# A change to a kernel

A Trainium2 kernel in Tile for eight cores. Each change is traced through the code before it is run; then its result is given, and at the end why.

## The inputs

From the reference program:

~~~python
kernel_name = 'mk_conv_preact_d1_conv_nchw768_r2_e411df'
_drawn_inputs = setup_float32
def setup_float32(seed: int=0):
    np.random.seed(seed)
    _w = jnp.asarray
    def _rec_inputs():
        import jax
        import jax.numpy as jnp
        _gk = jax.random.key(0)
        x = -0.0002221 + 1 * jax.random.normal(jax.random.fold_in(_gk, 1), (32, 384, 32, 32), jnp.float32)
        return x
    x = _rec_inputs()
    def _L0_conv_setup():
        import jax, jax.numpy as jnp
        import numpy as np
        DIM = 384
        HEADS = 12
        B, C, H, W = (32, DIM, 32, 32)
        key = jax.random.key(0)
        k1, k2, k3, k4 = jax.random.split(key, 4)
        x = jax.random.normal(k1, (B, C, H, W), dtype=jnp.float32)
        scale = 1.0 / np.sqrt(DIM)
        qkv_w = jax.random.normal(k2, (DIM, DIM), dtype=jnp.float32) * scale
        temp = jnp.ones((HEADS, 1), dtype=jnp.float32)
        out_w = jax.random.normal(k3, (DIM, DIM), dtype=jnp.float32) * scale
        out_b = jax.random.normal(k4, (DIM,), dtype=jnp.float32) * 0.01
        return {'x': x, 'qkv_w': qkv_w, 'temp': temp, 'out_w': out_w, 'out_b': out_b}
    _L0_conv_all = _L0_conv_setup()
    _L0_conv_in = {k: v for k, v in _L0_conv_all.items() if k in ('qkv_w', 'temp', 'out_w', 'out_b')}
    del _L0_conv_all
    return {'x': x, 'L0_conv_qkv_w': _L0_conv_in['qkv_w'], 'L0_conv_temp': _L0_conv_in['temp'], 'L0_conv_out_w': _L0_conv_in['out_w'], 'L0_conv_out_b': _L0_conv_in['out_b']}
def setup_float32(seed=0):
    import zlib
    import numpy as np
    out = dict(_drawn_inputs(seed))
    spreads = {'L0_conv_temp': (1.0, 0.6)}
    factors = {'L0_conv_out_b': 6.263}
    for name, (base, spread) in spreads.items():
        noise = np.random.default_rng([zlib.crc32(name.encode()), seed]).standard_normal(out[name].shape)
        drawn = base * np.exp(spread * noise) if base else spread * noise
        out[name] = jnp.asarray(drawn.astype(out[name].dtype))
    for name, factor in factors.items():
        out[name] = (out[name] * factor).astype(out[name].dtype)
    return out
def setup_inputs():
    return {k: jnp.asarray(v).astype(jnp.bfloat16) for k, v in setup_float32(0).items()}
~~~

## The kernel

This version passes the check below.

~~~python
from contextlib import ExitStack
from concourse import mybir
from concourse.libnrt import PhysicalAddress, get_dma_mask_from_physical, logical_to_physical_core_id
BF = mybir.dt.bfloat16
F32 = mybir.dt.float32
I32 = mybir.dt.int32
ET = mybir.EngineType
ALU = mybir.AluOpType
ACTF = mybir.ActivationFunctionType
AX = mybir.AxisListType
NB = 4
NLAND = 2
NWARM = 4
NPRE = 2
SEM = {}
FREE = 0
PIECES = [[(0, 1), (1, 3)], [(0, 2), (2, 3)]]
SEM = {}
FREE = 0
def pieces(b, u, s):
    if u:
        return [(0, 2), (2, 3)] if b + 1 < NB else [(0, 3)]
    return [(0, 1), (1, 3)] if s == 0 or b + 1 < NB else [(0, 3)]
def sender(s, u, k0):
    if (u, k0) == (1, 2):
        return min(s, 1)
    return min(s, 2) if (u, k0) == (0, 0) else s
for _b in range(NB):
    for _s in range(7):
        for _u in range(2):
            for _k, _ in PIECES[_u]:
                _g = sender(_s, _u, _k)
                if _g < _s:
                    SEM[_b, _s, _u, _k] = SEM[_b, _g, _u, _k]
                elif _b >= NLAND:
                    SEM[_b, _s, _u, _k] = SEM[_b - NLAND, _s, _u, _k]
                else:
                    SEM[_b, _s, _u, _k] = FREE
                    FREE += 1
def input_shard_spec():
    return {"x": (("core_a", "core_b", "hbm"), None, None, None)}
def _route(src, dst, node):
    return PhysicalAddress.from_phys(dst, node_id=node), get_dma_mask_from_physical(src, dst)
def kernel(tc, ins, outs):
    nc = tc.nc
    V, A, T, P = nc.vector, nc.scalar, nc.tensor, nc.gpsimd
    out = outs[0]
    o4 = out.rearrange("b (p k) (u v) w -> b u p k (v w)", k=3, u=2)
    x = ins["x"].rearrange("b (p k) h w -> b p k (h w)", k=3)
    with ExitStack() as es:
        cp = es.enter_context(tc.sbuf_pool(name="const", bufs=1))
        sb = es.enter_context(tc.sbuf_pool(name="sb", bufs=2))
        s1 = es.enter_context(tc.sbuf_pool(name="s1", bufs=1))
        ps = es.enter_context(tc.psum_pool(name="ps", bufs=1))
        def big(tag="e"):
            return ps.tile([128, 512], F32, tag=tag, name=tag, bufs=3)
        def small(shape, dt):
            return ps.tile(shape, dt, tag="sm", name="sm", bufs=2)
        xt = [cp.tile([128, 3, 1024], BF, name=f"x{b}") for b in range(NB)]
        land = [[cp.tile([128, 2, 1536], BF, name=f"land{r}_{s}") for s in range(7)] for r in range(NLAND)]
        qn = cp.tile([128, 3, 384], BF, name="qn")
        on = cp.tile([128, 3, 384], BF, name="on")
        tb = cp.tile([128, 12], BF, name="tb")
        bb = cp.tile([128, 3], BF, name="bb")
        for k in range(3):
            for u in range(2):
                nc.sync.dma_start(out=xt[0][:, k, u * 512:u * 512 + 512], in_=x[0, :, k, u * 512:u * 512 + 512])
        nc.sync.dma_start(out=qn[:], in_=ins["L0_conv_qkv_w"].rearrange("(j p) c -> p j c", p=128))
        nc.sync.dma_start(out=on[:], in_=ins["L0_conv_out_w"].rearrange("(p k) c -> p k c", k=3))
        nc.sync.dma_start(out=tb[:], in_=ins["L0_conv_temp"].rearrange("h o -> (h o)").partition_broadcast(128))
        nc.sync.dma_start(out=bb[:], in_=ins["L0_conv_out_b"].rearrange("(p k) -> p k", k=3))
        for b in range(1, NB):
            nc.sync.dma_start(out=xt[b][:], in_=x[b])
        ident = cp.tile([128, 128], BF, name="ident")
        G = cp.tile([128, 128], F32, name="G")
        G32 = cp.tile([128, 32], BF, name="G32")
        nth = cp.tile([128, 1], F32, name="nth")
        Ga = cp.tile([128, 128], F32, name="Ga")
        msk = cp.tile([128, 3, 12], F32, name="msk")
        msk2 = cp.tile([128, 2, 12], F32, name="msk2")
        E = cp.tile([128, 384], BF, name="E")
        ones = cp.tile([128, 128], BF, name="ones")
        wrm = cp.tile([128, 512], BF, name="wrm")
        eps5 = cp.tile([128, 2], F32, name="eps5")
        eps8 = cp.tile([128, 24], F32, name="eps8")
        zero = cp.tile([1, 128], BF, name="zero")
        mhalf = cp.tile([128, 1], F32, name="mhalf")
        scr = cp.tile([128, 1], F32, name="scr")
        piTs = [cp.tile([128, 1024], BF, name=f"piT{i}") for i in range(2)]
        V.memset(wrm[:].bitcast(F32), 0.5)
        V.memset(scr[:], 1.0)
        V.memset(eps5[:, 0:1], 0.0)
        V.memset(eps5[:, 1:2], 1e-5)
        V.memset(eps8[:], 1e-8)
        V.memset(mhalf[:], -0.5)
        V.memset(nth[:], 1.0 / 12288.0)
        V.memset(ones[:], 1.0)
        V.memset(zero[:], 0.0)
        for t in piTs:
            V.memset(t[:].bitcast(F32), 0.0)
        def band(t, pattern, mult, width):
            P.affine_select(out=t, in_=t, compare_op=ALU.is_ge, fill=0.0, base=0, pattern=pattern, channel_multiplier=mult)
            P.affine_select(out=t, in_=t, compare_op=ALU.is_ge, fill=0.0, base=width - 1,
                            pattern=[[-s, n] for s, n in pattern], channel_multiplier=-mult)
        P.memset(G32[:], 1.0)
        band(G32[:], [[-4, 32]], 1, 4)
        P.memset(ident[:], 1.0)
        band(ident[:], [[-1, 128]], 1, 1)
        P.memset(G[:], 0.25)
        band(G[:].rearrange("p (g f) -> p g f", f=4), [[-4, 32], [0, 4]], 1, 4)
        P.tensor_scalar(out=Ga[:], in0=G[:], scalar1=1.0 / 3072.0, scalar2=None, op0=ALU.mult)
        P.memset(msk[:], 1.0)
        band(msk[:], [[128, 3], [-32, 12]], 1, 32)
        def late_consts():
            P.memset(msk2[:], 1.0)
            band(msk2[:].rearrange("p a (j h) -> p (a j) h", h=4), [[0, 6], [-32, 4]], 1, 32)
            P.memset(E[:], 1.0)
            band(E[:], [[1, 384]], -32, 32)
        bias = cp.tile([128, 3], F32, name="bias")
        maskt = cp.tile([128, 3, 12], F32, name="maskt")
        w1T = cp.tile([128, 3, 384], BF, name="w1T")
        w2T = cp.tile([128, 3, 3, 128], BF, name="w2T")
        cc = es.enter_context(tc.collective(replica_groups=[list(range(8))],
                                            shared_outs=[t[:] for lr in land for t in lr],
                                            sems=FREE + NB - NLAND))
        def warm(n, width=512):
            if n:
                pd = big()
                for _ in range(n):
                    T.matmul(pd[:, :width], lhsT=wrm[:, :128], rhs=wrm[:, :width], start=True, stop=True)
        def bn(b, st, pieces, lo, hi):
            for n in range(lo, hi):
                k, a, e = pieces[n]
                V.bn_stats(out=st[:, n], in_=xt[b][:, k, a:e])
        FULL = [(k, u * 512, u * 512 + 512) for k in range(3) for u in range(2)]
        def fold(b, st, pg):
            mv = sb.tile([128, 2], F32, name="mv")
            nm = sb.tile([128, 1], F32, name="nm")
            ve = sb.tile([128, 1], F32, name="ve")
            rs = sb.tile([128, 1], F32, name="rs")
            mh = sb.tile([128, 2], BF, name="mh")
            gs = sb.tile([128, 2], F32, name="gs")
            wp = sb.tile([128, 3, 384], BF, name="wp")
            def aggr():
                V.bn_aggr(out=mv[:], in_=st[:])
            def ex2():
                V.scalar_tensor_tensor(out=mv[:, 1:2], in0=mv[:, 0:1], scalar=mv[:, 0:1], in1=mv[:, 1:2],
                                       op0=ALU.mult, op1=ALU.add)
            def group():
                T.matmul(pg[:], lhsT=G[:], rhs=eps5[:], start=True, stop=False)
                T.matmul(pg[:], lhsT=G[:], rhs=mv[:], start=False, stop=True)
            def evac():
                V.tensor_scalar(out=nm[:], in0=pg[:, 0:1], scalar1=pg[:, 0:1], scalar2=-1.0, op0=ALU.mult, op1=ALU.mult)
            def msq():
                V.tensor_copy(gs[:], pg[:])
            def var():
                V.tensor_scalar(out=ve[:], in0=nm[:], scalar1=(gs if b == 1 else pg)[:, 1:2], scalar2=1e-5, op0=ALU.add, op1=ALU.max)
                P.tensor_tensor(out=rs[:], in0=ve[:], in1=mhalf[:], op=ALU.pow)
            def mhi():
                V.tensor_copy(mh[:, 0:1], gs[:, 0:1])
            def mlo():
                V.tensor_tensor(out=mh[:, 1:2], in0=gs[:, 0:1], in1=mh[:, 0:1], op=ALU.subtract)
            def scale():
                for k in range(3):
                    (P if b == 1 else V).tensor_scalar(out=wp[:, k], in0=w1T[:, k], scalar1=rs[:], scalar2=None, op0=ALU.mult)
            return (wp, mh), [aggr, ex2, group, evac, msq, var, mhi, mlo, scale]
        def stats0():
            xb = xt[0]
            pg = small([128, 2], F32)
            px = small([128, 32], F32)
            late_consts()
            sa = sb.tile([128, 6], F32, name="sa")
            se2 = sb.tile([128, 1], F32, name="se2")
            S4 = sb.tile([128, 32, 4], F32, name="S4")
            ja = s1.tile([128, 512], BF, name="ja")
            jv = s1.tile([128, 512], BF, name="jv")
            for n, (k, a, e) in enumerate(FULL):
                for t in range(a, e, 128):
                    T.matmul(px[:], lhsT=xb[:, k, t:t + 128], rhs=G32[:], start=(n == 0 and t == a), stop=(n == 5 and t + 128 == e))
                if n < 5:
                    warm(1, 256)
                if n % 2:
                    A.activation(out=ja[:], in_=xb[:, k, a:e], func=ACTF.Square, accum_out=sa[:, n:n + 1])
                else:
                    V.scalar_tensor_tensor(out=jv[:], in0=xb[:, k, a:e], scalar=1.0, in1=xb[:, k, a:e], op0=ALU.mult,
                                           op1=ALU.mult, accum_out=sa[:, n:n + 1])
            V.tensor_copy(S4[:], px[:].unsqueeze(2).to_broadcast([128, 32, 4]))
            T.matmul(pg[:], lhsT=G[:], rhs=eps5[:], start=True, stop=False)
            V.tensor_reduce(out=se2[:], in_=sa[:], axis=AX.X, op=ALU.add)
            def w1tr(k):
                pt = big("em"[k % 2])[:].bitcast(BF)
                for j in range(3):
                    T.transpose(pt[:, j * 128:(j + 1) * 128], qn[:, j, k:384:3], ident[:])
                A.copy(w1T[:, k], pt[:, :384])
            T.matmul(pg[:, 0:1], lhsT=S4[:].rearrange("p g f -> p (g f)"), rhs=nth[:], start=False, stop=False)
            T.matmul(pg[:, 1:2], lhsT=Ga[:], rhs=se2[:], start=False, stop=True)
            w1tr(0)
            w1tr(1)
            w1tr(2)
            res, steps = fold(0, None, pg)
            for f in steps[3:]:
                f()
            V.tensor_copy(bias[:], bb[:])
            V.tensor_copy(maskt[:, 0], tb[:])
            for j in (2, 1, 0):
                V.tensor_tensor(out=maskt[:, j], in0=msk[:, j], in1=maskt[:, 0], op=ALU.mult)
            for j in range(3):
                pt = big("em"[j % 2])[:].bitcast(BF)
                for k in range(3):
                    T.transpose(pt[:, k * 128:(k + 1) * 128], on[:, k, j * 128:(j + 1) * 128], ident[:])
                A.mul(w2T[:, j].rearrange("p k m -> p (k m)"), pt[:, :384], -1.0)
            warm(NPRE)
            return res
        def sample(b, wp, mh, fill, more):
            xb = xt[b]
            if more:
                st1 = sb.tile([128, 6, 6], F32, name="st")
            nbn = iter(range(6))
            def stat(n=1):
                for _ in range(n if more else 0):
                    i = next(nbn)
                    bn(b + 1, st1, FULL, i, i + 1)
            w = sb.tile([128, 3, 1024], BF, name="w")
            wq = sb.tile([128, 3, 1024], BF, name="wq")
            wqT = sb.tile([128, 3, 8, 128], BF, name="wqT")
            nrm = sb.tile([128, 3, 2], F32, name="nrm")
            inv = sb.tile([128, 3], F32, name="inv")
            Bm = sb.tile([128, 3, 12], BF, name="Bm")
            nb = sb.tile([128, 3], F32, name="nb")
            pws, pts = {}, {}
            half = [slice(0, 512), slice(512, 1024)]
            def mm(j, u, ks=(0, 1, 2)):
                if 0 in ks:
                    pws[j, u] = big("em"[u])
                pw = pws[j, u]
                for k in ks:
                    T.matmul(pw[:], lhsT=wp[:, k, j * 128:(j + 1) * 128], rhs=xb[:, k, half[u]], start=(k == 0), stop=(k == 2))
            def sq(j, u):
                A.activation(out=wq[:, j, half[u]], in_=pws[j, u][:], func=ACTF.Square, bias=nb[:, j:j + 1],
                             accum_out=nrm[:, j, u:u + 1])
            def cpw(j, u, eng):
                if eng is not A:
                    eng.tensor_scalar(out=w[:, j, half[u]], in0=pws[j, u][:], scalar1=nb[:, j:j + 1], scalar2=None, op0=ALU.add)
                else:
                    A.activation(out=w[:, j, half[u]], in_=pws[j, u][:], func=ACTF.Identity, bias=nb[:, j:j + 1])
            def nadd(js):
                V.tensor_tensor(out=inv[:, js], in0=nrm[:, js, 0], in1=nrm[:, js, 1], op=ALU.add)
            def nmax(js):
                V.tensor_scalar(out=inv[:, js], in0=inv[:, js], scalar1=1e-24, scalar2=None, op0=ALU.max)
            def nboth(j):
                V.tensor_scalar(out=inv[:, j:j + 1], in0=nrm[:, j, 0:1], scalar1=nrm[:, j, 1:2], scalar2=1e-24,
                                op0=ALU.add, op1=ALU.max)
            def nrec(js):
                V.reciprocal(inv[:, js], inv[:, js])
            def nmask(js):
                n = js.stop - js.start
                V.tensor_tensor(out=Bm[:, js], in0=maskt[:, js], in1=inv[:, js].unsqueeze(2).to_broadcast([128, n, 12]),
                                op=ALU.mult)
            def tr(j):
                pt = pts[j] = big("eme"[j])[:].bitcast(BF)
                for t in range(8):
                    T.transpose(pt[:, t * 128:(t + 1) * 128], wq[:, j, t * 128:(t + 1) * 128], ident[:])
            def trc(j, eng, lo=0, hi=1024):
                o = wqT[:, j].rearrange("p t m -> p (t m)")[:, lo:hi]
                if eng is A:
                    A.copy(o, pts[j][:, lo:hi])
                else:
                    V.tensor_copy(o, pts[j][:, lo:hi])
            mm(0, 0, (0, 1))
            pb = small([128, 3, 2], F32)
            for j in range(3):
                for k in range(3):
                    T.matmul(pb[:, j], lhsT=wp[:, k, j * 128:(j + 1) * 128], rhs=mh[:], start=(k == 0), stop=(k == 2))
            mm(0, 0, (2,))
            V.tensor_reduce(out=nb[:], in_=pb[:], axis=AX.X, op=ALU.add, negate=True)
            for j, u in ((0, 1), (1, 0), (1, 1), (2, 0), (2, 1)):
                mm(j, u)
            for j in range(3):
                for u in range(2):
                    sq(j, u)
            js01, js2 = slice(0, 2), slice(2, 3)
            pss = small([128, 8, 12], F32)
            res = steps = None
            def step(i):
                if more:
                    steps[i]()
            if b:
                stat(2)
                cpw(0, 0, V)
                stat()
                cpw(0, 1, V)
                cpw(1, 0, V)
            else:
                res, steps = fold(1, st1, small([128, 2], F32))
                stat(4)
                cpw(0, 0, V)
                stat()
            nadd(js01)
            nmax(js01)
            nrec(js01)
            nmask(js01)
            if b == 0:
                stat()
            nboth(2)
            if b == 0:
                step(0)
            nrec(js2)
            nmask(js2)
            tr(0)
            if b:
                cpw(1, 1, A)
            else:
                step(1)
                cpw(0, 1, A)
                cpw(1, 0, A)
            cpw(2, 0, A)
            T.matmul(pss[:].rearrange("p t h -> p (t h)"), lhsT=zero[:], rhs=zero[:, :96], start=True, stop=False)
            for j in range(3):
                for t in range(8):
                    T.matmul(pss[:, t], lhsT=wq[:, j, t * 128:(t + 1) * 128], rhs=Bm[:, j], start=False,
                             stop=(j == 2 and t == 7))
            tr(1)
            if b == 0:
                step(2)
            tr(2)
            if b:
                trc(0, V)
            if b == 1:
                warm(1)
            mx = sb.tile([128, 8], F32, name="mx")
            V.tensor_reduce(out=mx[:], in_=pss[:], axis=AX.X, op=ALU.max)
            sc = sb.tile([128, 8, 12], F32, name="sc")
            V.tensor_tensor(out=sc[:], in0=pss[:], in1=mx[:].unsqueeze(2).to_broadcast([128, 8, 12]), op=ALU.subtract)
            A.activation(out=sc[:], in_=sc[:], func=ACTF.Exp)
            if b:
                stat()
            trc(1, A)
            if b:
                trc(2, A)
            else:
                trc(2, A, 0, 512)
            fill(False)
            cpw(2, 1, A)
            if b == 0:
                cpw(1, 1, A)
            fill(True)
            pd = small([128, 2, 12], F32)
            T.matmul(pd[:].rearrange("p a h -> p (a h)"), lhsT=G[:], rhs=eps8[:], start=True, stop=False)
            se = sb.tile([128, 8], F32, name="se")
            V.tensor_reduce(out=se[:], in_=sc[:], axis=AX.X, op=ALU.add)
            if b == 0:
                step(3)
            V.reciprocal(se[:], se[:])
            if b == 0:
                step(4)
            pi = sb.tile([128, 8, 12], BF, name="pi")
            V.tensor_tensor(out=pi[:], in0=sc[:], in1=se[:].unsqueeze(2).to_broadcast([128, 8, 12]), op=ALU.mult)
            piT = piTs[b % 2]
            ptp = small([12, 1024], BF)
            for t in range(8):
                T.transpose(ptp[:, t * 128:(t + 1) * 128], pi[:, t], ident[:])
            if b:
                stat()
            else:
                step(5)
                trc(0, V)
                trc(2, V, 512, 1024)
            V.tensor_copy(piT[0:12, :512], ptp[:, :512])
            if b:
                A.copy(piT[0:12, 512:], ptp[:, 512:])
                stat()
            else:
                V.tensor_copy(piT[0:12, 512:], ptp[:, 512:])
            y = sb.tile([128, 3, 1024], BF, name="y")
            ot = sb.tile([128, 2, 3, 512], BF, name="ot")
            pps, pos, pbs = {}, {}, {}
            pooled = [(1, 0), (1, 1)] if more else []
            def expand(u, j):
                pps[u, j] = big()
                T.matmul(pps[u, j][:], lhsT=E[:, j * 128:(j + 1) * 128], rhs=piT[:, half[u]], start=True, stop=True)
            def resid(u, k):
                pos[u, k] = big("m")
                if (u, k) not in pooled:
                    T.matmul(pos[u, k][:], lhsT=ident[:], rhs=xb[:, k, half[u]], start=True, stop=False)
            def pe(u, j):
                pbs[u, j] = sb.tile([128, 512], BF, tag="pb", name="pb", bufs=4)
                if b:
                    A.mul(pbs[u, j][:], pps[u, j][:], na[:, j:j + 1])
                else:
                    A.copy(pbs[u, j][:], pps[u, j][:])
            def ym(u, j):
                V.tensor_tensor(out=y[:, j, half[u]], in0=w[:, j, half[u]], in1=pbs[u, j][:], op=ALU.mult)
            def yd(u, j):
                V.scalar_tensor_tensor(out=y[:, j, half[u]], in0=pps[u, j][:], scalar=na[:, j:j + 1], in1=w[:, j, half[u]],
                                       op0=ALU.mult, op1=ALU.mult)
            def mm2(u, k, js):
                if u == 1:
                    resid(1, k)
                for j in js:
                    T.matmul(pos[u, k][:], lhsT=ow[:, j, k], rhs=y[:, j, half[u]],
                             start=((u, k) in pooled and j == js[0]), stop=(j == js[-1]))
            def ev(u, k):
                if (u, k) in pooled:
                    tmp = sb.tile([128, 512], BF, tag="tmp", name="tmp", bufs=3)
                    A.activation(out=tmp[:], in_=pos[u, k][:], func=ACTF.Identity, bias=bias[:, k:k + 1])
                    P.tensor_tensor(out=ot[:, u, k], in0=tmp[:], in1=xb[:, k, half[u]], op=ALU.add)
                else:
                    A.activation(out=ot[:, u, k], in_=pos[u, k][:], func=ACTF.Identity, bias=bias[:, k:k + 1])
            for t in range(8):
                T.matmul(pd[:], lhsT=ones[:], rhs=pi[:, t].unsqueeze(1).to_broadcast([128, 2, 12]), start=False, stop=False)
            for j in (0, 1, 2) if b else (1, 0, 2):
                for t in range(8):
                    T.matmul(pd[:, 0, 4 * j:4 * j + 4], lhsT=wqT[:, j, t], rhs=pi[:, t, 4 * j:4 * j + 4],
                             start=False, stop=(j == 2 and t == 7))
            for j in range(3):
                expand(0, j)
            if b:
                for k in range(3):
                    resid(0, k)
            else:
                for j in range(3):
                    pe(0, j)
                for k in range(2):
                    resid(0, k)
                    expand(1, k)
            dm = sb.tile([128, 2, 3, 4], F32, name="dm")
            ds = sb.tile([128, 2, 3], F32, name="ds")
            na = sb.tile([128, 3], F32, name="na")
            if b and more:
                res, steps = fold(b + 1, st1, small([128, 2], F32))
            V.tensor_tensor(out=dm[:].rearrange("p a j h -> p a (j h)"), in0=pd[:], in1=msk2[:], op=ALU.mult)
            if b:
                step(0)
            V.tensor_reduce(out=ds[:], in_=dm[:], axis=AX.X, op=ALU.add)
            if b:
                step(1)
            V.reciprocal(na[:], ds[:, 0])
            V.tensor_tensor(out=na[:], in0=ds[:, 1], in1=na[:], op=ALU.mult)
            if b == 0:
                ow = s1.tile([128, 3, 3, 128], BF, name="ow")
                def fw(j, ks, eng):
                    if eng is A:
                        A.mul(ow[:, j, ks], w2T[:, j, ks], na[:, j:j + 1])
                    else:
                        V.tensor_scalar(out=ow[:, j, ks], in0=w2T[:, j, ks], scalar1=na[:, j:j + 1], scalar2=None, op0=ALU.mult)
                k0, k12 = slice(0, 1), slice(1, 3)
                js = (0, 1, 2)
                fw(0, k0, V)
                fw(1, k0, V)
                ym(0, 0)
                ym(0, 1)
                fw(2, k0, A)
                ym(0, 2)
                for j in js:
                    T.matmul(pos[0, 0][:], lhsT=ow[:, j, 0], rhs=y[:, j, half[0]], start=False, stop=(j == 2))
                expand(1, 2)
                fw(2, k12, A)
                fw(0, k12, V)
                fw(1, k12, V)
                pe(1, 0)
                V.tensor_tensor(out=y[:, 2, half[1]], in0=pps[1, 2][:], in1=w[:, 2, half[1]], op=ALU.mult)
                step(6)
                ev(0, 0)
                mm2(0, 1, js)
                pe(1, 1)
                ym(1, 0)
                step(7)
                ym(1, 1)
                step(8)
                ev(0, 1)
                resid(0, 2)
                mm2(0, 2, js)
                ev(0, 2)
            else:
                ow = w2T
                js = (1, 0, 2)
                yd(0, 1)
                for j in (0, 2):
                    pe(0, j)
                step(2)
                step(3)
                ym(0, 0)
                step(4)
                ym(0, 2)
                step(5)
                expand(1, 1)
                for n, j in enumerate(js):
                    T.matmul(pos[0, 0][:], lhsT=ow[:, j, 0], rhs=y[:, j, half[0]], start=False, stop=(j == js[-1]))
                    if n < 2:
                        expand(1, (0, 2)[n])
                pe(1, 0)
                pe(1, 2)
                ev(0, 0)
                yd(1, 1)
                step(6)
                ym(1, 0)
                step(7)
                ym(1, 2)
                step(8)
                for k in (1, 2):
                    mm2(0, k, js)
                    ev(0, k)
            exchange(b, ot, (0, 0, 3))
            for k in range(2):
                mm2(1, k, js)
                ev(1, k)
            def rest(evac):
                if evac:
                    ev(1, 2)
                    exchange(b, ot, (1, 2, 3) if more else (1, 0, 3))
                else:
                    mm2(1, 2, js)
            if more:
                exchange(b, ot, (1, 0, 2))
            else:
                rest(False)
                rest(True)
            return ot, rest, res
        def exchange(b, ot, part):
            lr = land[b % NLAND]
            cut = [(part[0], k0, k1) for k0, k1 in PIECES[part[0]] if part[1] <= k0 and k1 <= part[2]]
            for arm in tc.SwitchCoreId([ET.Pool, ET.SP]):
                me = arm.logical % 8
                six = range(1, 7)
                base = arm.logical - me
                def own(u, k0, k1):
                    nc.sync.dma_start(out=o4[b, u, :, k0:k1], in_=ot[:, u, k0:k1])
                def engines(s):
                    src = logical_to_physical_core_id(base + 1 + s, arm.node_id_4)
                    return bin(get_dma_mask_from_physical(src, arm.pa.phys)).count("1")
                def got(s, u, k0, k1):
                    piece = lr[s][:, u, k0 * 512:k1 * 512]
                    for p0, p1 in PIECES[u]:
                        senders = [r for r in range(7) if sender(r, u, p0) == s]
                        if senders and k0 <= p0 and p1 <= k1:
                            cc.wait_inc(cc.sems[SEM[b, s, u, p0]], sum(engines(r) for r in senders),
                                        acquire=[lr[r][:, u, p0 * 512:p1 * 512] for r in senders])
                    nc.sync.dma_start(out=o4[4 * (s + 1) + b, u, :, k0:k1],
                                      in_=piece.rearrange("p (k f) -> p k f", f=512))
                if me == 0:
                    if part == (0, 0, 3) and b == 0:
                        cc.wait_entry_barrier(synchronizes=[])
                        own(0, 0, 1)
                        got(0, 0, 0, 1)
                        got(1, 0, 0, 1)
                        own(0, 1, 2)
                        own(0, 2, 3)
                        got(2, 0, 0, 1)
                        got(0, 0, 1, 3)
                        for s in range(3, 7):
                            got(s, 0, 0, 1)
                        for s in six:
                            got(s, 0, 1, 3)
                    else:
                        for p in cut:
                            own(*p)
                        for p in cut:
                            got(0, *p)
                        for p in cut:
                            for s in six:
                                got(s, *p)
                    if part == (1, 2, 3) and 0 < b <= NB - NLAND:
                        for s in range(7):
                            dst = logical_to_physical_core_id(base + 1 + s, arm.node_id_4)
                            pa, mask = _route(arm.pa.phys, dst, arm.node_id_4)
                            cc.remote_sem_update(cc.sems[FREE + b - 1], pid=pa.pnc, routing_id=pa.rid,
                                             dma_engine_mask=mask & -mask, release=[land[(b - 1) % NLAND][s][:]])
                else:
                    dst = logical_to_physical_core_id(base, arm.node_id_4)
                    pa, mask = _route(arm.pa.phys, dst, arm.node_id_4)
                    if b >= NLAND and part == (0, 0, 3):
                        cc.wait_inc(cc.sems[FREE + b - NLAND], 1, acquire=[], block_collective=True)
                    for u, k0, k1 in cut:
                        cc.remote_dma(lr[me - 1][:, u, k0 * 512:k1 * 512], ot[:, u, k0:k1].rearrange("p k f -> p (k f)"),
                                      remote_sem=cc.sems[SEM[b, me - 1, u, k0]], pid=pa.pnc,
                                      routing_id=pa.rid, dma_engine_mask=mask)
        with tc.manual_schedule(engines={ET.PE, ET.Activation, ET.DVE, ET.Pool}):
            A.activation(out=scr[:], in_=scr[:], func=ACTF.Exp)
            warm(NWARM)
            nxt = stats0()
            fill = lambda evac: None
            for b in range(NB):
                ot, rest, nxt = sample(b, *nxt, fill, b + 1 < NB)
                fill = rest or (lambda evac: None)
~~~

## The check

Each version is built for the chip and then run in the instruction-level simulator with its race detector on. The run must end, and the outputs must be finite and agree with the reference within bounds. A version can fail by a data race, a semaphore race, a deadlock, NaN or inf, wrong values, a read of memory that it has not written, or a refusal by the build. The simulator fills memory that was never written with NaN and refuses most reads of bytes that still belong to an earlier tile. Tile gives a tile its slot at its first write; tiles of one tag take their slots in the order in which the code first writes them, while other ready work may be reordered; a deadlock over slots is found when the kernel is built. The race detector takes semaphore waits and drains, with what follows from them, as order. Queue order serves between TensorE's matmuls and transposes, except in the row-tile case below; on another engine it does not order a compute instruction's write after an earlier compute instruction's read, whatever the distance. It also counts as data races, when nothing orders them, two engines on one PSUM bank and 32-partition quadrant, reads included; two matmuls from different row tiles of one tiling mode into one bank and quadrant; and two Pool instructions in which different Q7 cores both read or both write the same 16 partitions, the cores being counted from each operand's start partition. A wait on an engine's compute instruction covers its earlier compute instructions. Most reads of SBUF or PSUM bytes last written under another tensor's name are refused, padding included.

## Change 1, to the kernel above

~~~diff
--- before.py
+++ after.py
@@ -12,15 +12,11 @@
 NLAND = 2
 NWARM = 4
 NPRE = 2
-SEM = {}
-FREE = 0
 PIECES = [[(0, 1), (1, 3)], [(0, 2), (2, 3)]]
 SEM = {}
 FREE = 0
-def pieces(b, u, s):
-    if u:
-        return [(0, 2), (2, 3)] if b + 1 < NB else [(0, 3)]
-    return [(0, 1), (1, 3)] if s == 0 or b + 1 < NB else [(0, 3)]
+def pieces(b, s, u):
+    return [(0, 1), (1, 2), (2, 3)] if (b, s, u) == (0, 0, 0) else PIECES[u]
 def sender(s, u, k0):
     if (u, k0) == (1, 2):
         return min(s, 1)
@@ -28,7 +24,7 @@
 for _b in range(NB):
     for _s in range(7):
         for _u in range(2):
-            for _k, _ in PIECES[_u]:
+            for _k, _ in pieces(_b, _s, _u):
                 _g = sender(_s, _u, _k)
                 if _g < _s:
                     SEM[_b, _s, _u, _k] = SEM[_b, _g, _u, _k]
@@ -316,6 +312,8 @@
             cpw(2, 0, A)
             T.matmul(pss[:].rearrange("p t h -> p (t h)"), lhsT=zero[:], rhs=zero[:, :96], start=True, stop=False)
             for j in range(3):
+                if j == 2:
+                    fill(0)
                 for t in range(8):
                     T.matmul(pss[:, t], lhsT=wq[:, j, t * 128:(t + 1) * 128], rhs=Bm[:, j], start=False,
                              stop=(j == 2 and t == 7))
@@ -325,8 +323,6 @@
             tr(2)
             if b:
                 trc(0, V)
-            if b == 1:
-                warm(1)
             mx = sb.tile([128, 8], F32, name="mx")
             V.tensor_reduce(out=mx[:], in_=pss[:], axis=AX.X, op=ALU.max)
             sc = sb.tile([128, 8, 12], F32, name="sc")
@@ -339,13 +335,13 @@
                 trc(2, A)
             else:
                 trc(2, A, 0, 512)
-            fill(False)
-            cpw(2, 1, A)
-            if b == 0:
-                cpw(1, 1, A)
-            fill(True)
             pd = small([128, 2, 12], F32)
             T.matmul(pd[:].rearrange("p a h -> p (a h)"), lhsT=G[:], rhs=eps8[:], start=True, stop=False)
+            fill(1)
+            cpw(2, 1, A)
+            if b == 0:
+                cpw(1, 1, A)
+            fill(2)
             se = sb.tile([128, 8], F32, name="se")
             V.tensor_reduce(out=se[:], in_=sc[:], axis=AX.X, op=ALU.add)
             if b == 0:
@@ -393,8 +389,8 @@
             def yd(u, j):
                 V.scalar_tensor_tensor(out=y[:, j, half[u]], in0=pps[u, j][:], scalar=na[:, j:j + 1], in1=w[:, j, half[u]],
                                        op0=ALU.mult, op1=ALU.mult)
-            def mm2(u, k, js):
-                if u == 1:
+            def mm2(u, k, js, fresh=True):
+                if u == 1 and fresh:
                     resid(1, k)
                 for j in js:
                     T.matmul(pos[u, k][:], lhsT=ow[:, j, k], rhs=y[:, j, half[u]],
@@ -504,21 +500,25 @@
             for k in range(2):
                 mm2(1, k, js)
                 ev(1, k)
-            def rest(evac):
-                if evac:
+            def rest(stage):
+                if stage == 0:
+                    resid(1, 2)
+                elif stage == 1:
+                    mm2(1, 2, js, False)
+                else:
                     ev(1, 2)
                     exchange(b, ot, (1, 2, 3) if more else (1, 0, 3))
-                else:
-                    mm2(1, 2, js)
             if more:
                 exchange(b, ot, (1, 0, 2))
             else:
-                rest(False)
-                rest(True)
+                for stage in range(3):
+                    rest(stage)
             return ot, rest, res
+        late = []
         def exchange(b, ot, part):
             lr = land[b % NLAND]
-            cut = [(part[0], k0, k1) for k0, k1 in PIECES[part[0]] if part[1] <= k0 and k1 <= part[2]]
+            def cut(s=1):
+                return [(part[0], k0, k1) for k0, k1 in pieces(b, s, part[0]) if part[1] <= k0 and k1 <= part[2]]
             for arm in tc.SwitchCoreId([ET.Pool, ET.SP]):
                 me = arm.logical % 8
                 six = range(1, 7)
@@ -530,7 +530,7 @@
                     return bin(get_dma_mask_from_physical(src, arm.pa.phys)).count("1")
                 def got(s, u, k0, k1):
                     piece = lr[s][:, u, k0 * 512:k1 * 512]
-                    for p0, p1 in PIECES[u]:
+                    for p0, p1 in pieces(b, s, u):
                         senders = [r for r in range(7) if sender(r, u, p0) == s]
                         if senders and k0 <= p0 and p1 <= k1:
                             cc.wait_inc(cc.sems[SEM[b, s, u, p0]], sum(engines(r) for r in senders),
@@ -544,21 +544,30 @@
                         got(0, 0, 0, 1)
                         got(1, 0, 0, 1)
                         own(0, 1, 2)
+                        got(0, 0, 1, 2)
                         own(0, 2, 3)
                         got(2, 0, 0, 1)
-                        got(0, 0, 1, 3)
+                        got(0, 0, 2, 3)
                         for s in range(3, 7):
                             got(s, 0, 0, 1)
                         for s in six:
                             got(s, 0, 1, 3)
-                    else:
-                        for p in cut:
+                    elif part != (1, 2, 3):
+                        if late:
+                            late.pop()()
+                        for p in cut():
                             own(*p)
-                        for p in cut:
+                        for p in cut():
                             got(0, *p)
-                        for p in cut:
+                        for p in cut():
                             for s in six:
                                 got(s, *p)
+                    else:
+                        def rest():
+                            own(*part)
+                            for s in range(7):
+                                got(s, *part)
+                        late.append(rest)
                     if part == (1, 2, 3) and 0 < b <= NB - NLAND:
                         for s in range(7):
                             dst = logical_to_physical_core_id(base + 1 + s, arm.node_id_4)
@@ -570,7 +579,7 @@
                     pa, mask = _route(arm.pa.phys, dst, arm.node_id_4)
                     if b >= NLAND and part == (0, 0, 3):
                         cc.wait_inc(cc.sems[FREE + b - NLAND], 1, acquire=[], block_collective=True)
-                    for u, k0, k1 in cut:
+                    for u, k0, k1 in cut(me - 1):
                         cc.remote_dma(lr[me - 1][:, u, k0 * 512:k1 * 512], ot[:, u, k0:k1].rearrange("p k f -> p (k f)"),
                                       remote_sem=cc.sems[SEM[b, me - 1, u, k0]], pid=pa.pnc,
                                       routing_id=pa.rid, dma_engine_mask=mask)
@@ -578,7 +587,7 @@
             A.activation(out=scr[:], in_=scr[:], func=ACTF.Exp)
             warm(NWARM)
             nxt = stats0()
-            fill = lambda evac: None
+            fill = lambda stage: None
             for b in range(NB):
                 ot, rest, nxt = sample(b, *nxt, fill, b + 1 < NB)
-                fill = rest or (lambda evac: None)
+                fill = rest or (lambda stage: None)
~~~

### Trace

1. The hunks in order.
 - Header: duplicate SEM/FREE removed; `pieces(b, s, u)` gives three pieces for (0,0,0), else `PIECES[u]`.
 - SEM loop: iterates `pieces(_b, _s, _u)`, so one more semaphore.
 - `sample`: `fill(0)` before the j == 2 `pss` matmuls; PSUM tag "m".
 - `warm(1)` at b == 1 removed; tag "e".
 - `pd` (tag "sm") and its first matmul move before `fill(1)`, `cpw(2, 1, A)`, `fill(2)`.
 - `mm2` gains `fresh`; `rest` gets three stages.
 - `late = []`; `cut` becomes a function of s.
 - `got` loops over `pieces(b, s, u)`; core 0's b = 0 list splits `got(0, 0, 1, 3)`.
 - Core 0's part (1,2,3) is stored in `late` and run in a later exchange; senders use `cut(me - 1)`.
 - The `fill` lambdas are renamed.

2. Semaphore table. Per batch, u=0 k=0 has leaders s=0,1,2 (3), u=0 k=1 has 7, u=1 k=0 has 7, u=1 k=2 has 2: 19. Two batches give 38, plus SEM[0,0,0,2] = 39; with `NB - NLAND` = 2 more, 41, below 256. For b=2, `SEM[_b - NLAND, ...]` finds keys k=0 and 1 from b=0. Key (0,0,0,2) is never looked up by b=2, because `pieces(2,0,0)` is (0,1),(1,3). No missing key.

3. Split piece. Sender me=1, b=0 uses `cut(0)`: DMAs for (0,1),(1,2),(2,3), each on its own semaphore. Core 0 calls got(0,0,0,1), got(0,0,1,2), got(0,0,2,3). In the middle call only p0=1 satisfies `k0 <= p0 and p1 <= k1`, with senders=[0]; columns 512:1024 are acquired and then stored. The last waits for k=2, columns 1024:1536. Cores me=2..7 use (0,1),(1,3), which `got(s, 0, 1, 3)` matches. Each sent piece has one wait, and no bytes are read before theirs.

4. PSUM tag "m" in sample(1): pws[0,1], pws[1,1], pws[2,1] fill three slots. `fill(0)` then runs `resid(1, 2)` of sample 0 and needs the first. Its readers are `sq(0, 1)` on ScalarE and `cpw(0, 1, V)`; both come earlier in their queues and need no later TensorE work. `tr(1)` needs pws[1,1] released, by `cpw(1, 1, A)`, issued after `tr(0)` and independent of it. Later resid(0,0), resid(0,1) and resid(0,2) need the slots freed by `trc(1, A)`, `cpw(2, 1, A)` and `ev(1, 2)` from `fill(2)`. All three precede those allocations in ScalarE order. No slot cycle.

5. The accumulation group. `resid` for (1,2) has start=True, since (1,2) is not in `pooled`. `mm2(1, 2, js, False)` then adds with start=False and stops on its last j. The pss, transposes and `pd` matmuls between them write other tiles' banks. The Trainium skill's PSUM page states that a first matmul clears bits only in its own bank and quadrants, so the residual survives. For b=3 the three stages run back to back, with the same operations as before.

6. `pd` moved: in b ≥ 1 tag "sm" holds pb, then pss. `pd` takes pb's slot, freed by the VectorE reduction into `nb`. In b=0 the order is pb, pss, pg, pd; `pd` waits for pss's last VectorE read (`sc`), which waits on nothing after it. `fill` is empty at b=0, so TensorE order there is unchanged. The removed `warm` wrote an "e" tile that nothing read. Without it, b=1 expands take e3, e1, e2, freed by cpw(2,0), trc(0), trc(2).

7. Deferred receive, order of calls. exchange(0,(1,2,3)) in sample(1) stores the closure; exchange(1,(0,0,3)) pops it. Batch 1's is stored in sample(2) and popped at exchange(2,(0,0,3)); batch 2's is popped at exchange(3,(0,0,3)). Batch 3 ends with (1,0,3), which never defers, so `late` ends empty and every output is stored. `own(*part)` reads `ot` of batch b while batch b+1's is live: two buffers, two tiles.

8. Is a landing buffer released before its deferred read? The update at b=1 releases land[0] at exchange(1,(1,2,3)), after batch 0's closure ran in exchange(1,(0,0,3)). At b=2 it releases land[1], after batch 1's closure ran in exchange(2,(0,0,3)). `release=[land[(b - 1) % NLAND][s][:]]` names those bytes, and the waits precede the reads. So b=2 increments of shared semaphores follow b=0 waits. Remote senders need no release for batches 0 and 1, so no cross-core cycle arises.

9. Does the stored closure still see core 0's values? `rest` calls `own` and `got` by name, and `got` calls `engines`, which uses `base` and `arm`. These are loop variables of an `exchange` call that has finished, so they hold the last arm's. `own` uses only b, u, ot and o4: unaffected. `engines(s)` however becomes the mask count toward the last arm's `arm.pa.phys`, core 7 if arms come in order. The deferred waits, `engines(0)` and the sum over r=1..6, are therefore formed for the wrong destination, src=7 to dst=7 included. If the mask size is the same for every pair on the chip, the counts are unchanged. If it differs, a larger count hangs, and a smaller one passes the wait early.

10. The sizes of `get_dma_mask_from_physical` results are left out. The Trainium skill's DMA page states that the engine choice fixes the links of a route, and that a NeuronCore has 16 SDMA engines; it does not say that masks between cores of one chip differ in size. `base` is the same for the eight arms of one chip. No printed line shows a differing count, so this remains a real but unproved risk.

11. Weighing. Pieces, PSUM slots, accumulation, buffer release and semaphore reuse all close on printed lines. The riskiest new access is the deferred read of `land` in `late.pop()()`. Its order against reuse closes with `release=[land[(b - 1) % NLAND][s][:]]`; its count rests on equal mask sizes. If those differ, a hang comes first for a larger count, a race for a smaller one. With no line showing a difference, a pass is the likelier forecast.

Verdict before the run: it passes the check (chance of passing: 60 in 100).

### Result

The version failed with a semaphore race.

~~~text
concourse.bass_interp.WorkerRaceCondition: Worker process crashed during simulation: 1 (exit code 1)
Worker 1 raised bass_rust.SemaphoreRace: SP (I-114465) waits for semaphore $105 collective_4_88 >= 8, which can be met part-way through core 1 (I-5016) (incremented it to 16): on hardware the wait may pass before all of it has landed.
~~~

## Trying a fix

Step 9 found this: the deferred `got` calls `engines` with the last arm's `arm`. SP waits on $105 for 8, while core 1's send raises it to 16, so mask sizes differ. Core 0's arm values must stay with `rest` through `got` and `engines`.

~~~diff
--- before.py
+++ after.py
@@ -526,8 +526,8 @@
                 def own(u, k0, k1):
                     nc.sync.dma_start(out=o4[b, u, :, k0:k1], in_=ot[:, u, k0:k1])
-                def engines(s):
-                    src = logical_to_physical_core_id(base + 1 + s, arm.node_id_4)
-                    return bin(get_dma_mask_from_physical(src, arm.pa.phys)).count("1")
-                def got(s, u, k0, k1):
+                def engines(s, base=base, node=arm.node_id_4, phys=arm.pa.phys):
+                    src = logical_to_physical_core_id(base + 1 + s, node)
+                    return bin(get_dma_mask_from_physical(src, phys)).count("1")
+                def got(s, u, k0, k1, engines=engines):
                     piece = lr[s][:, u, k0 * 512:k1 * 512]
                     for p0, p1 in pieces(b, s, u):
@@ -564,5 +564,5 @@
                                 got(s, *p)
                     else:
-                        def rest():
+                        def rest(got=got):
                             own(*part)
                             for s in range(7):
~~~

Default arguments are evaluated in the `me == 0` arm that defines `rest`, so `rest` keeps that arm's `got`, which keeps its `engines` and destination. The deferred waits then use the same counts as the immediate ones. No tile, semaphore or transfer is added. The remaining risk is a second fault hidden by the first, in the deferred order or the moved TensorE work; the releases and two `ot` buffers close on the printed lines, so a pass is likely. Chance of passing: 88 in 100.

The patched version passed the check.

The pass confirms that binding the arm's values at definition removes the wrong count, and shows no second fault behind it; the patched version was not run on a chip. The patch cures the fault: the deferred waits now announce what the senders add. It adds no order and gives up no part of the change. `own` reads nothing of the arm, so it needed no binding.

## Why change 1 failed

Python looks up a closure's free names when it runs, not when it is stored. Before the change, each `got` ran inside the arm whose `arm` it read, so its count belonged to its own destination.

On a chip this does harm: the message says that the wait may pass before all has landed, and the Trainium skill's DMA page states that only the full count shows that the data has landed. The store could copy stale bytes of `land`.

The trace in hindsight. Step 9 found the fault and even wrote that a smaller count "passes the wait early". Step 10 then set it aside because mask sizes were unseen, and step 11 forecast a pass, treating equal sizes as the likelier case.

The printed code spoke against that assumption. `engines(s)` takes the mask of each pair anew, and `sum(engines(r) for r in senders)` adds them one by one, which a single constant size would not need. It was certain that the count was taken for the wrong destination; open was only whether it differed from the right one, and a difference in either direction fails.

The recounted semaphores of step 2, the "m" slots of step 4 and the order in step 8 hold; step 8 speaks of the order of waits, reads and releases, not of the counts. The patched version changes none of them, and it passed.

To carry over. When a receive is put off in a closure created inside a loop over core arms, check which arm each captured name holds when the closure runs, above all where a wait's count is computed per pair of cores.
